# A change to a kernel

A Trainium2 kernel in raw Bass. Each change is traced through the code before it is run; then its result is given, and at the end why.

## The inputs

The reference program's inputs, by name, type and shape:

~~~text
x: float32 [8, 256, 256]
ctx_1024: float32 [8, 256, 256]
mask_Bx1xSxS2_if1: int32 [8, 1, 256, 256]
mask_BxSxS2_if1: int32 [8, 256, 256]
L0_xattn_wq: float32 [256, 256]
L0_xattn_bq: float32 [256]
L0_xattn_wk: float32 [256, 256]
L0_xattn_bk: float32 [256]
L0_xattn_wv: float32 [256, 256]
L0_xattn_bv: float32 [256]
L0_xattn_wo: float32 [256, 256]
L0_xattn_bo: float32 [256]
L0_ffn_W1: float32 [8, 256, 1024]
L0_ffn_b1: float32 [8, 1024]
L0_ffn_W2: float32 [8, 1024, 256]
L0_ffn_b2: float32 [8, 256]
L0_ffn_Wr: float32 [256, 8]
L0_ffn_br: float32 [8]
L1_ffn_w_gate: int32 [768, 256]
L1_ffn_w_up: int32 [768, 256]
L1_ffn_w_down: int32 [256, 768]
L2_xattn_Wq: float32 [256, 256]
L2_xattn_Wkv: float32 [512, 256]
L2_xattn_Wo: float32 [256, 256]
L2_ffn_Wg: float32 [256, 8]
L2_ffn_bg: float32 [8]
L2_ffn_W1: float32 [8, 256, 1024]
L2_ffn_b1: float32 [8, 1024]
L2_ffn_W2: float32 [8, 1024, 256]
L2_ffn_b2: float32 [8, 256]
L3_xattn_Wq: float32 [256, 256]
L3_xattn_bq: float32 [256]
L3_xattn_Wk: float32 [256, 256]
L3_xattn_bk: float32 [256]
L3_xattn_Wv: float32 [256, 256]
L3_xattn_bv: float32 [256]
L3_xattn_Wo: float32 [256, 256]
L3_xattn_bo: float32 [256]
L3_ffn_g_info: float32 [12, 2, 256]
L3_ffn_W_qkv: float32 [256, 768]
L3_ffn_W_proj: float32 [256, 256]
L3_ffn_b_proj: float32 [256]
~~~

## The kernel

This version passes the check below. Parts that the changes do not touch are left out, as marked.

~~~python
from contextlib import ExitStack
import numpy as np
import concourse.bass as bass
from concourse import mybir
F32 = mybir.dt.float32
BF16 = mybir.dt.bfloat16
I32 = mybir.dt.int32
U32 = mybir.dt.uint32
ALU = mybir.AluOpType
ACT = mybir.ActivationFunctionType
AX = mybir.AxisListType
P = 128
B, S, D = 8, 256, 256
TOK = B * S
NT = TOK // P
# ... lines 16 to 21 left out
BIG = 1.0e30
# ... lines 23 to 27 left out
E = 8
# ... lines 29 to 46 left out
    def sb(self, name, shape, dt=F32):
        return self.ctx.enter_context(self.nc.sbuf_tensor(f"{self.name}_{name}", shape, dt))
    def ps(self, name, shape, dt=F32):
        return self.ctx.enter_context(self.nc.psum_tensor(f"{self.name}_{name}", shape, dt))
    def sem(self, name):
        self.sems.append(self.ctx.enter_context(self.nc.semaphore(f"{self.name}_{name}")))
        return self.sems[-1]
# ... lines 54 to 58 left out
class RowStats:
# ... lines 60 to 81 left out
    def root(self, act, g):
# ... lines 83 to 87 left out
        nc.scalar.activation(self.std[:, a:z], self.mv[:, a:z, 1], ACT.Sqrt, bias=self.epst[:, 0:1]).then_inc(self.rooted, 1)
# ... lines 89 to 91 left out
def picked_attention(nc, name, x, ident, ones, rstd, mean, evens, scale, w, ctxT, mask, ahead):
    U, HALF = B * STEPS, PER_QT
    NY = U // HALF
    with Scope(nc, name) as s:
# ... lines 96 to 100 left out
        xn, xnT, kvT = s.sb("xn", [P, 2, QT, D]), s.sb("xnT", [P, 2, DC, S]), s.sb("kvT", [P, 2, DC, S])
# ... lines 102 to 151 left out
        gn_set, gs_set, rooted, e_in, e_turned, e_set, e_out, c_done, f_done, r_done, flagged, step = (
# ... lines 153 to 219 left out
        def _(pe):
# ... lines 221 to 307 left out
            def out_project(y):
# ... lines 309 to 311 left out
                nc.tensor.matmul(psX[:, 1, :], ident[:], x[:, y, :], start=False, stop=True).then_inc(out_ps, 1)
# ... lines 313 to 400 left out
            nc.tensor.transpose(psE[0:2, 0:P], ends[:], ident[:]).then_inc(e_turned, 1)
# ... lines 402 to 405 left out
            nc.tensor.transpose(psF[0:4 * NT, 0:P], col[:].rearrange("p f t -> p (f t)"), ident[:]).then_inc(f_done, 1)
        @block.gpsimd
        def _(pool):
# ... lines 409 to 423 left out
            def pick(u):
# ... lines 425 to 427 left out
                nc.gpsimd.tensor_tensor(prob[:, u % 4, :, :], expd[:, u % 2, :, :], rest[:, u % 2, :, :], ALU.subtract).then_inc(picked, 1)
# ... lines 429 to 440 left out
        def _(act):
# ... lines 442 to 449 left out
            def read_x(b):
# ... lines 451 to 453 left out
                nc.scalar.activation(xnT[:, b % 2, :, :], made[:], ACT.Copy).then_inc(xT_ev, 1)
            def read_q(b, e):
# ... lines 456 to 458 left out
                for c in range(DC):
                    last = nc.scalar.activation(q2[:, b % 2, e, c, :], made[:, c, :], ACT.Identity, bias=bq2[:, e, c:c + 1],
                                                scale=qscale[:, e:e + 1])
# ... lines 462 to 481 left out
            def copy_scores(u):
# ... lines 483 to 485 left out
                nc.scalar.activation(raw_sc[:, u % 2, :, :], sc[u % 2][:], ACT.Copy).then_inc(raw_set, 1)
            def exponents(u):
                act.wait_ge(max_done, u + 1)
                nc.scalar.activation(nmax[:, u % 2, :], top8[:, u % 2, :, 0], ACT.Copy, scale=-1.0).then_inc(nmax_set, 1)
# ... lines 490 to 510 left out
            def copy_transposes(u):
# ... lines 512 to 514 left out
                nc.scalar.activation(probT[:, u % 2, :, :, :].rearrange("p k e q -> p (k e q)"),
                                     psT[u % 2][:].rearrange("p k e q -> p (k e q)"), ACT.Copy).then_inc(pT_done, 1)
            def widen_sums(y):
# ... lines 518 to 520 left out
                nc.scalar.activation(rinv[:], inv[:].unsqueeze(2).to_broadcast([P, H, DK]), ACT.Copy).then_inc(rinv_set, 1)
            def read_sums(y):
# ... lines 523 to 525 left out
                nc.scalar.activation(rT[:].rearrange("p c n -> p (c n)"), psX[:, 0, :], ACT.Copy).then_inc(rT_done, 1)
            def read_out(y):
                act.wait_ge(out_ps, y + 1)
                nc.scalar.activation(x[:, y, :], psX[:, 1, :], ACT.Copy).then_inc(x_done, 1)
# ... lines 530 to 545 left out
            def ahead_normalise(g):
# ... lines 547 to 553 left out
                for t in range(QT):
                    last = nc.scalar.activation(a_xn[:, t, :], x[:, QT * g + t, :], ACT.Identity, bias=a_offset[:, g % 2, t:t + 1],
                                                scale=a_rstd[:, g % 2, t:t + 1])
# ... lines 557 to 563 left out
            def ahead_read_x(g):
# ... lines 565 to 567 left out
                nc.scalar.activation(a_xT[:], made[:], ACT.Copy).then_inc(a_xT_ev, 1)
            def ahead_read_q(g):
# ... lines 570 to 576 left out
                nc.scalar.activation(a_sq[:], made[:], ACT.Square, scale=scale).then_inc(a_q_ev, 1)
            def ahead_read_k(g):
# ... lines 579 to 581 left out
                nc.scalar.activation(a_k[:, g % 2, 2, :, :], made[:], ACT.Copy).then_inc(a_k_ev, 1)
# ... lines 583 to 667 left out
        def _(dve):
# ... lines 669 to 720 left out
            def then(ins):
                n_steps[0] += 1
                ins.then_inc(step, 1)
                dve.wait_ge(step, n_steps[0])
# ... lines 725 to 733 left out
            nc.vector.tensor_scalar(qscale[:], even[:, 0:2], scale, None, ALU.mult)
            for e in range(2):
                last = nc.vector.tensor_scalar(bq2[:, e, :], Bc["bq"][:], even[:, e:e + 1], scale, ALU.mult, ALU.mult)
# ... lines 737 to 767 left out
            nc.vector.scalar_tensor_tensor(out=t2[:], in0=reg[:], scalar=BIG, in1=sim[:], op0=ALU.mult, op1=ALU.add)
            then(nc.vector.scalar_tensor_tensor(out=t1[:], in0=reg[:], scalar=-BIG, in1=sim[:], op0=ALU.mult, op1=ALU.add))
# ... lines 770 to 774 left out
            nc.vector.tensor_scalar(end_by[:], ident[0:2, 0:2], end[:, 0:1], None, ALU.mult).then_inc(e_set, 1)
# ... lines 776 to 782 left out
            then(nc.vector.tensor_tensor(t1[:], col[:, 0, :], reg[:], ALU.subtract))
            then(nc.vector.tensor_scalar(col[:, 1, :], col[:, 0, :], -1.0, 1.0, ALU.mult, ALU.add))
            nc.vector.tensor_scalar(col[:, 2, :], col[:, 1, :], -BIG, None, ALU.mult)
            nc.vector.tensor_scalar(col[:, 3, :], t1[:], -BIG, None, ALU.mult).then_inc(c_done, 1)
            dve.wait_ge(f_done, 1)
            nc.vector.tensor_copy(rows[:], psF[0:4 * NT, 0:P]).then_inc(r_done, 1)
def paired_attention(nc, name, x, ident, rstd, mean, evens, scale, w, o_at, ctxT=None, rope=None, groups=None, kv_at=None, x_in=None, store=None, made_at=None, route=None):
    NQ, LATE = 4 * B, 5
    LAST = NQ + (11 if route is None else 14)
    with Scope(nc, name) as s:
# ... lines 793 to 798 left out
        xn = s.sb("xn", [P, 2, QT, D]) if made_at is None else None
# ... lines 800 to 835 left out
        bank = [s.ps(f"bank{g}", [P, 2, S]) for g in range(8)]
# ... lines 837 to 972 left out
        def _(pe):
# ... lines 974 to 982 left out
            def busy(out, n):
                keep_busy(nc, out[:].rearrange("p e n -> p (e n)"), ident, n)
            def x_turned(b):
# ... lines 986 to 989 left out
                for c in range(DC):
                    for t in range(QT):
                        mm = nc.tensor.transpose(out[:, c, t * P:t * P + P], xn[:, b % 2, t, c * P:c * P + P], ident[:])
# ... lines 993 to 1041 left out
            def maxima_turned(b):
                out = take("nm", b)
                pe.wait_ge(max_done, 16 * (b + 1))
                for c in range(DC):
                    for qt in range(QT):
                        mm = nc.tensor.transpose(out[:, c, qt * P:qt * P + P], nm[:, b % 2, qt, c, :], ident[:])
# ... lines 1048 to 1077 left out
            def rows_turned(g):
                out = take("fx", g)
                pe.wait_ge(xc_set, g + 1)
                for c in range(DC):
                    for t in range(QT):
                        mm = nc.tensor.transpose(out[:, c, t * P:t * P + P], xc[:, t, c * P:c * P + P], ident[:])
# ... lines 1084 to 1100 left out
            def register_turns(b):
                out = take("rt", b)
                pe.wait_ge(rg_prob, b + 1)
                for kc in range(QT):
                    mm = nc.tensor.transpose(out[:, 0, kc * RG:kc * RG + RG], rg_p[:, kc * P:kc * P + P], ident[0:RG, 0:RG])
# ... lines 1106 to 1172 left out
        def _(pool):
            def normalise(b):
# ... lines 1175 to 1178 left out
                for t in range(QT):
                    n = b * QT + t
                    last = nc.gpsimd.tensor_scalar(xn[:, b % 2, t, :], x[:, n, :], nmean[:, n:n + 1], rstd[:, n:n + 1],
                                                   ALU.add, ALU.mult)
                last.then_inc(x_norm, 1)
            def add_bias(b):
                if "bo" in Br:
                    if made_at is None:
                        pool.wait_ge(x_norm, b + 1)
                    nc.gpsimd.tensor_tensor(x[:, b * QT:b * QT + QT, :], x[:, b * QT:b * QT + QT, :],
                                            Br["bo"][:].unsqueeze(1).to_broadcast([P, QT, D]), ALU.add).then_inc(bo_in, 1)
            def turn(b):
                pool.wait_ge(q_shuf, b + 1)
                nc.gpsimd.tensor_tensor(qf[:, b % 2, :, :], qf[:, b % 2, :, :], cosT[:].unsqueeze(1).to_broadcast([P, DC, S]), ALU.mult)\
                    .then_inc(q_cos, 1)
                nc.gpsimd.tensor_tensor(turned[:, b % 2, :, :], turned[:, b % 2, :, :],
                                        sinT[:].unsqueeze(1).to_broadcast([P, DC, S]), ALU.mult).then_inc(q_sin, 1)
# ... lines 1196 to 1217 left out
            def register_queries(b):
# ... lines 1219 to 1221 left out
                for c in range(DC):
                    for e in range(2):
                        ins = nc.gpsimd.tensor_tensor(rg_q[:, c, e:H:2, :], qd[:, b % 2, e, c, 0:REG].unsqueeze(1).to_broadcast([P, H // 2, REG]),
                                                      rg_sel[:, c, e:H:2].unsqueeze(2).to_broadcast([P, H // 2, REG]), ALU.mult)
# ... lines 1226 to 1263 left out
        def _(act):
            def read_x(b):
# ... lines 1266 to 1271 left out
                nc.scalar.activation(xnT[:, b % 2, :, :], bank_of("xT", b)[:], ACT.Copy).then_inc(xT_ev, 1)
            def read_q(b):
# ... lines 1274 to 1279 left out
                if "bq" in Bc:
                    for c in range(DC):
                        last = nc.scalar.activation(qf[:, b % 2, c, :], src[:, c, :], ACT.Identity, bias=bqs[:, c:c + 1], scale=scale)
                else:
                    last = nc.scalar.activation(qf[:, b % 2, :, :], src[:], ACT.Copy, scale=scale)
                last.then_inc(q_ev, 1)
            def read_k(b):
# ... lines 1287 to 1292 left out
                if "bk" in Bc:
                    for c in range(DC):
                        last = nc.scalar.activation(kf[:, b % 2, c, :], src[:, c, :], ACT.Identity, bias=Bc["bk"][:, c:c + 1], scale=1.0)
                else:
                    last = nc.scalar.activation(kf[:, b % 2, :, :], src[:], ACT.Copy)
# ... lines 1298 to 1305 left out
            def read_values(y):
# ... lines 1307 to 1309 left out
                nc.scalar.activation(oraw[:, y % 2, :, :], bank_of("pv", y)[:], ACT.Copy).then_inc(o_ev, 1)
            def register_exp(b):
# ... lines 1312 to 1314 left out
                nc.scalar.activation(rg_e[:], bank_of("rs", b)[0:RG, 0, :], ACT.Exp, bias=rg_nmax[:, 0:1],
                                     accum_out=rg_sum[:, 0:1]).then_inc(rg_exp, 1)
            def read_rows(g):
# ... lines 1318 to 1320 left out
                nc.scalar.activation(xcT[:], bank_of("fx", g)[:], ACT.Copy).then_inc(fx_ev, 1)
            def register_read(b):
# ... lines 1323 to 1325 left out
                nc.scalar.activation(rg_pT[:].rearrange("p k m -> p (k m)"), bank_of("rt", b)[:, 0, 0:QT * RG], ACT.Copy).then_inc(rg_read, 1)
            def register_half(b):
# ... lines 1328 to 1330 left out
                nc.scalar.activation(rg_x[:, b % 3, :, :], bank_of("rf", b)[:, 0, 0:DC * REG].rearrange("p (c r) -> p c r", c=DC), ACT.Copy,
                                     scale=0.5).then_inc(rg_half, 1)
# ... lines 1333 to 1335 left out
            if "bq" in Bc:
                nc.scalar.activation(bqs[:], Bc["bq"][:], ACT.Copy, scale=scale).then_inc(bqs_set, 1)
# ... lines 1338 to 1369 left out
        def _(dve):
# ... lines 1371 to 1451 left out
            def row_moments(g):
# ... lines 1453 to 1460 left out
                for t in range(QT):
                    n = QT * g + t
                    dve.wait_ge(r_moments, n + 1)
                    last = nc.vector.tensor_scalar(xc[:, t, :], x[:, n, :], mv[:, n, 0:1], None, ALU.subtract)
# ... lines 1465 to 1529 left out
        self.sem, self.base = sem, 0
def moe(nc, dma, name, k_top, x, ident, rstd, c, route, br, table, rows_x, rows_y):
    NB, KT = moe_blocks(k_top), k_top * NT
    rows_y = rows_y[0:P + KT * P + NB * P, :]
    with Scope(nc, name) as s:
# ... lines 1535 to 1539 left out
        xn = s.sb("xn", [P, NT, D])
# ... lines 1541 to 1546 left out
        nb, nb_end, first = s.sb("nb", [P, E]), s.sb("nb_end", [P, E]), s.sb("first", [P, E])
# ... lines 1548 to 1566 left out
        w_in, x_norm, eps_set, rooted, off_set, step, hot_done, ranked, exp_in, exp_out = (
            s.sem(n) for n in ("w_in", "x_norm", "eps_set", "rooted", "off_set", "step", "hot_done", "ranked", "exp_in", "exp_out"))
# ... lines 1569 to 1578 left out
        def _(sp):
            sp.dma_start(br_sb[:], br).then_inc(w_in, 16)
            for g in range(4):
                sp.wait_ge(x_norm, 4 * (g + 1))
                sp.dma_start(rows_x[4 * g * P:4 * (g + 1) * P, :].rearrange("(t p) d -> p t d", p=P), xn[:, 4 * g:4 * g + 4, :])\
# ... lines 1584 to 1592 left out
        def _(pe):
            def turn(j):
# ... lines 1595 to 1597 left out
                for c_ in range(DC):
                    mm = nc.tensor.transpose(psX[:, c_ * P:c_ * P + P], xs[:, j % 4, c_ * P:c_ * P + P], ident[:])
# ... lines 1600 to 1623 left out
            nc.tensor.matmul(sums[:, 0:KT * E], c["before"][:], hot_rows, start=True, stop=True)
# ... lines 1625 to 1631 left out
            keep_busy(nc, psX[:], ident, 4)
# ... lines 1633 to 1642 left out
        def _(act):
            def gelu(j):
# ... lines 1645 to 1647 left out
                for f in range(FC):
                    if f % 4 == 0:
                        act.wait_ge(h_done, 2 * j + f // 4 + 1)
                    nc.scalar.activation(hT[:, p, f, :], psH[2 * p + f // 4][:, f % 4, :], ACT.Gelu,
                                         bias=wt1[:, p, ROW_B1 + f:ROW_B1 + f + 1]).then_inc(g_done, 1)
            act.wait_ge(eps_set, 1)
            nc.scalar.activation(std[:], mv[:, :, 1], ACT.Sqrt, bias=epst[:, 0:1]).then_inc(rooted, 1)
            nc.scalar.activation(warm[:], epst[:], ACT.Exp)
            act.wait_ge(off_set, 1)
            for t in range(NT):
                nc.scalar.activation(xn[:, t, :], x[:, t, :], ACT.Identity, bias=offset[:, t:t + 1], scale=rstd[:, t:t + 1]).then_inc(x_norm, 1)
# ... lines 1659 to 1710 left out
        def _(dve):
            n_steps = [0]
            def then(ins):
                n_steps[0] += 1
                ins.then_inc(step, 1)
                dve.wait_ge(step, n_steps[0])
# ... lines 1717 to 1735 left out
            then(nc.vector.tensor_tensor(lg[:], lg_raw[:], rstd[:].unsqueeze(2).to_broadcast([P, NT, E]), ALU.mult))
            dve.wait_ge(w_in, 16)
            then(nc.vector.tensor_tensor(lg[:], lg[:], br_sb[:].unsqueeze(1).to_broadcast([P, NT, E]), ALU.add))
# ... lines 1739 to 1744 left out
            if k_top == 1:
                nc.vector.tensor_tensor(lg2[:], lg[:], top[:, :, 0:1].to_broadcast([P, NT, E]),
                                        ALU.subtract).then_inc(exp_in, 1)
            else:
                nc.vector.tensor_tensor(lg2[:, :, 0], top[:, :, 1], top[:, :, 0], ALU.subtract).then_inc(exp_in, 1)
# ... lines 1750 to 1752 left out
            for k in range(k_top):
                ins = nc.vector.tensor_tensor(hot[:, k, :, :], c["iota"][:, 0:E].unsqueeze(1).to_broadcast([P, NT, E]),
                                              idf[:, k, :].unsqueeze(2).to_broadcast([P, NT, E]), ALU.is_equal)
# ... lines 1756 to 1765 left out
            then(nc.vector.tensor_tensor(first[:], nb_end[:], nb[:], ALU.subtract))
            then(nc.vector.tensor_scalar(first[:], first[:], float(P), None, ALU.mult))
            then(nc.vector.tensor_tensor(ge[:], c["iota"][:, 0:NB].unsqueeze(2).to_broadcast([P, NB, E]),
                                         nb_end[:].unsqueeze(1).to_broadcast([P, NB, E]), ALU.is_ge))
# ... lines 1770 to 1777 left out
            then(nc.vector.tensor_tensor(pos[:], incl[:], tot[:].rearrange("p n e -> p e n"), ALU.subtract))
            then(nc.vector.tensor_tensor(pos[:], sums[:, 0:KT * E].rearrange("p (n e) -> p e n", e=E), pos[:], ALU.add))
            then(nc.vector.tensor_tensor(pos[:], pos[:], first[:].unsqueeze(2).to_broadcast([P, E, KT]), ALU.add))
# ... lines 1781 to 1787 left out
            then(nc.vector.tensor_tensor(at_b1, c["iota"][:, 0:NB].unsqueeze(1).to_broadcast([P, KT, NB]),
                                         blk[:].unsqueeze(2).to_broadcast([P, KT, NB]), ALU.is_equal))
            then(nc.vector.tensor_tensor(at_b0, at_b1, tile_no[:].unsqueeze(2).to_broadcast([P, KT, NB]), ALU.mult))
            nc.vector.tensor_scalar(at_b1, at_b1, c["lane"][:, 0:1], None, ALU.mult).then_inc(at_set, 1)
            for n in range(0, KT, CUT):
                nc.vector.tensor_tensor(at_r[:, n:n + CUT, :], c["iota"][:, 0:P].unsqueeze(1).to_broadcast([P, CUT, P]),
                                        rank[:, n:n + CUT].unsqueeze(2).to_broadcast([P, CUT, P]), ALU.is_equal).then_inc(at_set, 1)
# ... lines 1795 to 1826 left out
    for p in range(2):
        for counted in (w1_in, w2_in, rows_out):
            counted[p].base += 16 * ((NB + 1 - p) // 2)
    for p in range(4):
# ... lines 1831 to 1837 stand in the diff
def alignment(nc, x, ident, rstd, mean, consts, ctx, ctxT, dist, kv_w, k_at, kv_at):
    with Scope(nc, "dtw") as s:
        ctx_sb = s.sb("ctx", [P, NT, D])
# ... lines 1841 to 1847 left out
        xn = s.sb("xn", [P, 2, QT, D])
        xm2, xsq = s.sb("xm2", [P, 2, DC, S]), s.sb("xsq", [P, 2, DC, S])
        aT = s.sb("aT", [P, 4, DC, S])
# ... lines 1851 to 1858 stand in the diff
        via, v, dv = s.sb("via", [P, 2, SLOTS]), s.sb("v", [P, 2, 1 + SLOTS]), s.sb("dv", [P, SLOTS])
        pick_top, pick = s.sb("pick_top", [B, 2, S]), s.sb("pick", [P, 2, SLOTS])
        entry, mine = s.sb("entry", [B, CH]), s.sb("mine", [P, CH])
# ... lines 1862 to 1868 stand in the diff
        psS = [s.ps(f"psS{i}", [P, 512]) for i in range(2)]
        psG, psU, psE, psA = [psT[0], psT[1], psS[0], psS[1]], psB[0], psB[1], psD
        ends_ps = psE[:, 0:2 * QT * B].rearrange("p (k q b) -> p k q b", k=2, q=QT)
        ctx_in, tab_in = s.sem("ctx_in"), s.sem("tab_in")
        a_in, dd_out = [s.sem(f"a_in{p}") for p in range(4)], [s.sem(f"dd_out{p}") for p in range(2)]
        d_first, d_second = [s.sem(f"d_first{k}") for k in range(KB)], s.sem("d_second")
# ... lines 1875 to 1882 stand in the diff
        e_done, e_read, sides_set, laid, spread, added = (
            s.sem(n) for n in ("e_done", "e_read", "sides_set", "laid", "spread", "added"))
        kv_w_in, kv_ps, kv_ev, vd_one = (s.sem(n) for n in ("kv_w_in", "kv_ps", "kv_ev", "vd_one"))
# ... lines 1886 to 1889 left out
        def _(sp):
# ... lines 1891 to 1900 left out
            sp.dma_start(down_at[:], consts["down_at"]).then_inc(tab_in, 16)
            for b in range(B):
                if b >= 1 and b + 3 < B:
                    load(b + 3)
                sp.wait_ge(dd_done, b + 1)
                sp.dma_start(dist[b, :, :].rearrange("(t p) j -> p t j", p=P), d2[:, b % 2, :, :]).then_inc(dd_out[b % 2], 16)
            for p in range(2):
# ... lines 1908 to 1917 stand in the diff
            for i, b in enumerate(KV_ORDER):
                sp.wait_ge(kv_ev, 3 * (i + 1))
                sp.dma_start(kv_at[b, :, 4 * S:], vd[:, i % 2, :, :, :].rearrange("p t h m -> p (t h m)")).then_inc(kv_out[i % 2], 16)
# ... lines 1921 to 1926 left out
        def _(pe):
            def turn(b):
# ... lines 1929 to 1932 left out
                for c in range(DC):
                    for t in range(QT):
                        mm = nc.tensor.transpose(psT[b % 2][:, c * S + t * P:c * S + t * P + P],
                                                 xn[:, b % 2, t, c * P:c * P + P], ident[:])
                mm.then_inc(t_done, 1)
            def distances(b):
# ... lines 1939 to 1942 left out
                for t in range(QT):
                    for c in range(DC):
                        mm = nc.tensor.matmul(psD[b % 2][:, t, :], aT[:, b % 4, c, t * P:t * P + P], xm2[:, b % 2, c, :],
# ... lines 1946 to 1950 left out
                for c in range(DC):
                    mm = nc.tensor.matmul(psB[b % 2][:, 0:S], consts["ones"][:], xsq[:, b % 2, c, :], start=(c == 0),
                                          stop=(c == DC - 1))
                mm.then_inc(b_ps, 1)
            turn(0)
            for b in range(B):
# ... lines 1957 to 1969 stand in the diff
                if i >= 4:
                    pe.wait_ge(a_again[i - 4], 16)
                if i >= 2:
# ... lines 1973 to 1987 left out
            for n, c in enumerate(range(CH - 1, 0, -1)):
# ... lines 1989 to 1991 left out
                nc.tensor.matmul(psG[g % 4][0:B, n % 2 * S:n % 2 * S + S], consts["chunk_of"][:, c * B:c * B + B],
                                 dv[:, LAG * c:LAG * c + S], start=True, stop=True).then_inc(top_ps, 1)
            pe.wait_ge(walked, CH - 1)
            nc.tensor.matmul(psU[:, 0:CH], consts["batch_rows"][:], entry[:], start=True, stop=True).then_inc(entry_ps, 1)
            pe.wait_ge(spot_set, 2)
            for k in range(2):
                for q in range(QT):
                    mm = nc.tensor.matmul(ends_ps[:, k, q, :], spots[:, k, q * 8:q * 8 + 8, :].rearrange("p c r -> p (c r)"),
                                          consts["batch_of"][:], start=True, stop=True)
            mm.then_inc(e_done, 1)
            for b in range(B):
# ... lines 2003 to 2005 left out
                for t in range(QT):
                    for q in range(QT):
                        mm = nc.tensor.matmul(psA[b % 2][:, t, :], on[:, b % 2, q, t * P:t * P + P],
# ... lines 2009 to 2011 left out
        def _(pool):
            for b in range(B):
# ... lines 2014 to 2017 left out
                for t in range(QT):
                    n = b * QT + t
                    ins = nc.gpsimd.tensor_scalar(xn[:, b % 2, t, :], x[:, n, :], nmean[:, n:n + 1], rstd[:, n:n + 1],
                                                  ALU.add, ALU.mult)
                ins.then_inc(x_norm, 1)
# ... lines 2023 to 2030 stand in the diff
            nc.gpsimd.memset(v[:, :, 0:1], 0.0).then_inc(col_set, 1)
            nc.gpsimd.memset(entry[:, CH - 1:CH], TOP - S + 0.5).then_inc(col_set, 1)
            nc.gpsimd.memset(vd[:].rearrange("p i t h m -> p (i t h m)"), 1.0).then_inc(vd_one, 1)
        @block.scalar
        def _(act):
            def squares(b):
# ... lines 2037 to 2040 left out
                nc.scalar.activation(xsq[:, b % 2, :, :].rearrange("p c n -> p (c n)"), psT[b % 2][:], ACT.Square)\
                    .then_inc(sq_done, 1)
            def row_norms(b):
# ... lines 2044 to 2046 left out
                nc.scalar.activation(bb[:, b % 2, :], psB[b % 2][:, 0:S], ACT.Copy).then_inc(b_read, 1)
# ... lines 2048 to 2055 left out
            for b in range(B + 1):
# ... lines 2057 to 2061 left out
                        nc.scalar.activation(junk[:, n % 2, :], ctx_sb[:, n, :], ACT.Square,
                                             accum_out=aa[:, n:n + 1]).then_inc(aa_done, 1)
                    row_norms(b)
                if b + 1 < B:
# ... lines 2066 to 2076 stand in the diff
                act.wait_ge(kv_ps, 3 * i + 1)
                nc.scalar.activation(kx[:, i % 2, 0, :, :], psD[i % 2][:], ACT.Copy).then_inc(kv_ev, 1)
                act.wait_ge(kv_ps, 3 * i + 2)
                nc.scalar.activation(kx[:, i % 2, 1, :, :].rearrange("p c n -> p (c n)"), psT[i % 2][:], ACT.Copy).then_inc(kv_ev, 1)
# ... lines 2081 to 2083 left out
                for t in range(QT):
                    last = nc.scalar.activation(vd[:, i % 2, t, :, 0:DK],
                                                psB[i % 2][:, t * D:t * D + D].rearrange("p (h d) -> p h d", d=DK), ACT.Copy)
                last.then_inc(kv_ev, 1)
            act.wait_ge(e_read, 1)
            for b in range(B):
                if b >= 2:
                    act.wait_ge(laid, b - 1)
                for q in range(QT):
                    for k, sign in enumerate((-4.0, 4.0)):
                        ins = nc.scalar.activation(side[k][:, b % 2, q, :], consts["down"][:], ACT.Relu, bias=ends[:, k, q, b:b + 1],
                                                   scale=sign)
                ins.then_inc(sides_set, 1)
        @block.vector
        def _(dve):
            def minus_two(b):
# ... lines 2100 to 2102 left out
                nc.vector.tensor_scalar(xm2[:, b % 2, :, :].rearrange("p c n -> p (c n)"), psT[b % 2][:], -2.0, None,
# ... lines 2104 to 2116 left out
            stats.moments(dve, 1)
            minus_two(0)
            for b in range(B):
# ... lines 2120 to 2126 stand in the diff
                if t == S // 2:
# ... lines 2128 to 2139 stand in the diff
                done[0] += 1
                ins.then_inc(chain, 1)
                dve.wait_ge(chain, done[0])
            def flat(t):
                return t.rearrange("p r j -> p (r j)")
            down = consts["down"]
            above, above_left, beside = r[:, 0:WB, 2:], r[:, 0:WB, 1:1 + SLOTS], r[:, 1:1 + WB, 1:1 + SLOTS]
            dve.wait_ge(step, SLOTS)
            dve.wait_ge(tab_in, 16)
            dve.wait_ge(col_set, 5)
            nc.vector.tensor_tensor(dg[:, :, 1:], above_left, above, ALU.is_le)
            then(nc.vector.tensor_tensor(left[:, :, 1:], above, above_left, ALU.min))
            nc.vector.tensor_tensor(left[:, :, 1:], left[:, :, 1:], beside, ALU.is_gt)
            then(nc.vector.scalar_tensor_tensor(out=uz[:, :, 1:], in0=dg[:, :, 1:], scalar=0.75,
                                                in1=down_at[:].unsqueeze(1).to_broadcast([P, CH, SLOTS]), op0=ALU.mult, op1=ALU.add))
            then(nc.vector.tensor_tensor_scan(flat(uz[:]), flat(left[:]), flat(uz[:]), 0.0, ALU.mult, ALU.max))
            then(nc.vector.tensor_copy(v[:, 0, 1:], uz[:, 0, 1:]))
            for n in range(1, CH):
                old = v[:, (n - 1) % 2, :]
                then(nc.vector.tensor_tensor(via[:, 0, :], old[:, 0:SLOTS], dg[:, n, 1:], ALU.mult))
                then(nc.vector.tensor_tensor(via[:, 1, :], via[:, 0, :], old[:, 1:], ALU.max))
# ... lines 2161 to 2167 stand in the diff
                    dve.wait_ge(walked, n)
                nc.vector.scalar_tensor_tensor(out=pick_top[:, c % 2, :], in0=down[0:B, :], scalar=entry[:, c:c + 1],
                                               in1=psG[n // 2 % 4][0:B, n % 2 * S:n % 2 * S + S], op0=ALU.is_ge, op1=ALU.mult,
                                               accum_out=entry[:, c - 1:c]).then_inc(walked, 1)
            dve.wait_ge(entry_ps, 1)
            nc.vector.scalar_tensor_tensor(out=mine[:], in0=psU[:, 0:CH], scalar=1.0, in1=consts["chunk_is"][:], op0=ALU.mult,
                                           op1=ALU.mult, accum_out=u[:, CH:CH + 1]).then_inc(inner, 1)
            for n in range(CH - 1, -1, -1):
                dve.wait_ge(inner, CH - n)
                nc.vector.scalar_tensor_tensor(out=pick[:, n % 2, :], in0=down_at[:], scalar=u[:, n + 1:n + 2], in1=du[:, n, :],
                                               op0=ALU.is_ge, op1=ALU.mult, accum_out=u[:, n:n + 1]).then_inc(inner, 1)
            dve.wait_ge(inner, CH + 1)
            for k in range(2):
                nc.vector.tensor_tensor(spots[:, k, :, :], u[:, k:k + CH].unsqueeze(1).to_broadcast([P, CH, CH]),
                                        consts["chunk_is"][:].unsqueeze(2).to_broadcast([P, CH, CH]), ALU.mult).then_inc(spot_set, 1)
# ... lines 2183 to 2189 left out
            for b in range(B):
# ... lines 2191 to 2193 left out
                nc.vector.scalar_tensor_tensor(out=on[:, b % 2, :, :], in0=side[0][:, b % 2, :, :], scalar=1.0,
                                               in1=side[1][:, b % 2, :, :], op0=ALU.min, op1=ALU.min).then_inc(laid, 1)
# ... lines 2196 to 2201 left out
def gated_ffn(nc, name, x, ident, rstd, mean, w_gate, w_up, w_down, k_at, kv_at, rope, evens):
    with Scope(nc, name) as s:
# ... lines 2204 to 2209 left out
        xn, xnT = s.sb("xn", [P, 2, QT, D]), s.sb("xnT", [P, 2, DC, S])
# ... lines 2211 to 2241 left out
        def _(pool):
            pool.wait_ge(wave_in, 48)
            for b in range(B):
                pool.wait_ge(k_in[b % 2], 16 * (b // 2 + 1))
                for w, wave in enumerate((cosT, sinT)):
                    nc.gpsimd.tensor_tensor(kx[:, b % 2, w, :, :], kx[:, b % 2, w, :, :], wave[:].unsqueeze(1).to_broadcast([P, DC, S]),
# ... lines 2248 to 2258 left out
        def _(pe):
            def up(b, p, again):
                pe.wait_ge(x_norm, b + 1)
                pe.wait_ge(t_read, b)
                for c in range(DC):
                    for t in range(QT):
                        mm = nc.tensor.transpose(psT[:, c * S + t * P:c * S + t * P + P], xn[:, p, t, c * P:c * P + P], ident[:])
                mm.then_inc(t_done, 1)
                if not again:
                    keep_busy(nc, psG[0][:], ident, 1)
# ... lines 2269 to 2290 left out
            keep_busy(nc, psG[0][:], ident, 2)
# ... lines 2292 to 2307 left out
        def _(act):
# ... lines 2309 to 2317 left out
            nc.scalar.activation(W["u"][:].rearrange("p c n -> p (c n)"), raw["u"][:].rearrange("p c n -> p (c n)"), ACT.Copy, scale=QSCALE)\
# ... lines 2319 to 2326 left out
        def _(dve):
            def normalise(b, p, again):
                if again:
                    dve.wait_ge(t_done, b - 1)
                for t in range(QT):
                    ins = nc.vector.tensor_scalar(xn[:, p, t, :], x[:, b * QT + t, :], mean[:, bass.ds(b * QT + t, 1)],
                                                  rstd[:, bass.ds(b * QT + t, 1)], ALU.subtract, ALU.mult)
# ... lines 2334 to 2382 left out
def program(nc, t, out):
    with Scope(nc, "all") as s:
        x = s.sb("x", [P, NT, D])
        ident = s.sb("ident", [P, P])
        rstd, mean = s.sb("rstd", [P, NT]), s.sb("mean", [P, NT])
        consts = {"before": s.sb("before", [P, P]), "ones": s.sb("ones", [P, P]), "iota": s.sb("iota", [P, S]),
                  "lane": s.sb("lane", [P, 1]), "down": s.sb("down", [P, S]), "shift": s.sb("shift", [P, P]),
                  "outside": s.sb("outside", [P, 1]), "chunk_of": s.sb("chunk_of", [P, P]), "chunk_is": s.sb("chunk_is", [P, CH]),
# ... lines 2391 to 2396 left out
        first, rest = s.sem("first_rows"), s.sem("rest")
        tiles, all_in = RowStats.FIRST, 16 * (1 + len(consts))
        def load_rest(queue):
            queue.dma_start(x[:, tiles:, :], t["x"].rearrange("b (t p) d -> p (b t) d", p=P)[:, tiles:, :]).then_inc(rest, 16)
            for n, a in consts.items():
                queue.dma_start(a[:], t[f"c_{n}"]).then_inc(rest, 16)
        def load_first(queue):
            queue.dma_start(x[:, 0:tiles, :], t["x"].rearrange("b (t p) d -> p (b t) d", p=P)[:, 0:tiles, :]).then_inc(first, 16)
            queue.dma_start(ident[:], t["c_ident"]).then_inc(first, 16)
# ... lines 2406 to 2409 left out
        paired_attention(nc, "l0a", x, ident, rstd, mean, t["c_even"], DK ** -0.5,
                         weights("L0_", {k: k for k in ("wq", "wk", "wv", "wo", "bq", "bk", "bv", "bo")}), o_at, ctxT=t["ctxT"],
                         x_in=(first, rest, all_in, load_first, load_rest), route={**route, "wr": t["L0_wr"]})
        moe(nc, dma, "l0f", 1, x, ident, rstd, consts, route, t["L0_br"], (t["L0_table1"], t["L0_table2"]), rows_x, rows_y)
        dist = nc.dram_tensor("dist", (B, S, S), F32, kind="Internal").ap()
        k_at, kv_at = (nc.dram_tensor(n, (B, P, m * S), F32, kind="Internal").ap() for n, m in (("k_at", 4), ("kv_at", 8)))
        alignment(nc, x, ident, rstd, mean, {**consts, "down_at": t["c_down_at"]}, t["ctx"], t["ctxT"], dist,
                  (t["L2_wk"], t["L2_wk_pairs"], t["L2_wv"]), k_at, kv_at)
        gated_ffn(nc, "l1f", x, ident, rstd, mean, t["L1_gate"], t["L1_up"], t["L1_down"], k_at, kv_at, (t["c_cos"], t["c_sin"]), t["c_even"])
        paired_attention(nc, "l2a", x, ident, rstd, mean, t["c_even"], 1.0,
                         weights("L2_", {k: k for k in ("wq", "wo")}), o_at, rope=(t["c_cos"], t["c_sin"]), kv_at=kv_at,
                         route={**route, "wr": t["L2_wr"]})
        moe(nc, dma, "l2f", 2, x, ident, rstd, consts, route, t["L2_br"], (t["L2_table1"], t["L2_table2"]), rows_x, rows_y)
# ... lines 2423 to 2426 left out
        picked_attention(nc, "l3a", x, ident, consts["ones"], rstd, mean, t["c_even"], DK ** -0.5,
# ... lines 2428 to 2430 left out
        paired_attention(nc, "l3f", x, ident, rstd, mean, t["c_even"], DK ** -0.5, w, o_at, groups=flags, store=out,
                         made_at=(q_at, key_at, v_at))
def kernel(**inputs):
# ... lines 2434 to 2442 left out
    col_of = np.arange(SLOTS)[None, :] - LAG * (np.arange(P)[:, None] // B)
    arrays = {
# ... lines 2445 to 2452 left out
        "c_outside": c(np.where(np.arange(P) < B, np.float32(BIG), np.float32(0)).reshape(P, 1)),
# ... lines 2454 to 2518 left out
~~~

## The check

Each version is built for the chip and then run in the instruction-level simulator with its race detector on. The run must end, and the outputs must be finite and agree with the reference within bounds. A version can fail by a data race, a semaphore race, a deadlock, NaN or inf, wrong values, a read of memory that it has not written, or a refusal by the build. The simulator fills memory that was never written with NaN and refuses most reads of bytes that still belong to an earlier tile. The race detector takes semaphore waits and drains, with what follows from them, as order. Queue order serves between TensorE's matmuls and transposes, except in the row-tile case below; on another engine it does not order a compute instruction's write after an earlier compute instruction's read, whatever the distance. It also counts as data races, when nothing orders them, two engines on one PSUM bank and 32-partition quadrant, reads included; two matmuls from different row tiles of one tiling mode into one bank and quadrant; and two Pool instructions in which different Q7 cores both read or both write the same 16 partitions, the cores being counted from each operand's start partition. A wait on an engine's compute instruction covers its earlier compute instructions. Most reads of SBUF or PSUM bytes last written under another tensor's name are refused, padding included.

## Change 1, to the kernel above

~~~diff
--- before.py
+++ after.py
@@ -1831,7 +1831,7 @@
         rows_in[p].base += 16 * ((NB + 3 - p) // 4)
 KB = 16
 WB = S // KB
-LAG = 3
+LAG = 2
 SLOTS = S + LAG * (KB - 1)
 CH = 16
 TOP = 512.0
@@ -1851,8 +1851,8 @@
         bb = s.sb("bb", [P, 2, S])
         d2 = s.sb("d2", [P, 2, QT, S])
         junk = s.sb("junk", [P, 2, D])
-        d = s.sb("d", [P, WB, SLOTS])
-        near = s.sb("near", [P, 2, WB])
+        d = s.sb("d", [P, 1 + WB, SLOTS])
+        near = s.sb("near", [P, 2, 1 + WB])
         r = s.sb("r", [P, 1 + WB, 2 + SLOTS])
         left, dg, uz = (s.sb(n, [P, CH, 1 + SLOTS]) for n in ("left", "dg", "uz"))
         down_at = s.sb("down_at", [P, SLOTS])
@@ -1862,7 +1862,7 @@
         u = s.sb("u", [P, CH + 1])
         spots = s.sb("spots", [P, 2, CH, CH])
         ends = s.sb("ends", [P, 2, QT, B])
-        du, side, on = d, (xn, xsq), xm2
+        du, side, on = d[:, 1:, :], (xn, xsq), xm2
         psT = [s.ps(f"psT{i}", [P, 512]) for i in range(2)]
         psD = [s.ps(f"psD{i}", [P, QT, S]) for i in range(2)]
         psB = [s.ps(f"psB{i}", [P, 512]) for i in range(2)]
@@ -1875,8 +1875,8 @@
         x_norm, t_done, m2_done, sq_done, b_ps, b_read, d_ps, d2_done, cut, dd_done, aa_done = (
             s.sem(n) for n in ("x_norm", "t_done", "m2_done", "sq_done", "b_ps", "b_read", "d_ps",
                                "d2_done", "cut", "dd_done", "aa_done"))
-        corner, pad_set, near_set, step, moved, passed = (
-            s.sem(n) for n in ("corner", "pad_set", "near_set", "step", "moved", "passed"))
+        corner, pad_set, near_set, step, moved = (
+            s.sem(n) for n in ("corner", "pad_set", "near_set", "step", "moved"))
         col_set = s.sem("col_set")
         chain, row_set, top_ps, walked, entry_ps, inner, spot_set = (
             s.sem(n) for n in ("chain", "row_set", "top_ps", "walked", "entry_ps", "inner", "spot_set"))
@@ -1908,10 +1908,10 @@
                 sp.wait_ge(dd_out[p], 16 * (B // 2))
             sp.wait_ge(pad_set, 1)
             for k in range(KB):
-                sp.dma_start(d[B * k:B * k + B, :, LAG * k:LAG * k + S // 2], dist[:, WB * k:WB * k + WB, 0:S // 2])\
+                sp.dma_start(d[B * k:B * k + B, 1:, LAG * k:LAG * k + S // 2], dist[:, WB * k:WB * k + WB, 0:S // 2])\
                     .then_inc(d_first[k], 16)
             for k in range(KB):
-                sp.dma_start(d[B * k:B * k + B, :, LAG * k + S // 2:LAG * k + S], dist[:, WB * k:WB * k + WB, S // 2:S])\
+                sp.dma_start(d[B * k:B * k + B, 1:, LAG * k + S // 2:LAG * k + S], dist[:, WB * k:WB * k + WB, S // 2:S])\
                     .then_inc(d_second, 16)
             for t, a in zip(kv_sb, kv_w):
                 sp.dma_start(t[:], a.rearrange("(c p) n -> p c n", p=P)).then_inc(kv_w_in, 16)
@@ -1957,13 +1957,13 @@
                 if b + 1 < B:
                     turn(b + 1)
                 distances(b)
+            for p in range(2):
+                nc.tensor.matmul(psS[p][:, 0:SLOTS], ident[:], consts["outside"][:].to_broadcast([P, SLOTS]), start=True, stop=False,
+                                 skip_group_check=True)
             for t in range(LAG, SLOTS):
                 pe.wait_ge(step, t - LAG + 1)
-                if t >= LAG + 2:
-                    pe.wait_ge(passed, t - LAG - 1)
-                nc.tensor.matmul(psS[t % 2][:, 0:1], consts["shift"][:], r[:, WB, 2 + t - LAG:3 + t - LAG],
-                                 start=True, stop=True).then_inc(moved, 1)
-            pe.wait_ge(passed, SLOTS - LAG)
+                nc.tensor.matmul(psS[t % 2][:, t:t + 1], consts["shift"][:], r[:, WB, 2 + t - LAG:3 + t - LAG], start=False,
+                                 stop=(t >= SLOTS - 2), skip_group_check=True).then_inc(moved, 1)
             pe.wait_ge(kv_w_in, 48)
             pe.wait_ge(dd_done, B)
             for i, b in enumerate(KV_ORDER):
@@ -2023,8 +2023,9 @@
                 if b == 1:
                     nc.gpsimd.memset(d[:], 0.0).then_inc(pad_set, 1)
                 if b == 3:
+                    nc.gpsimd.memset(near[:], BIG).then_inc(corner, 1)
                     nc.gpsimd.memset(r[:], BIG).then_inc(corner, 1)
-            pool.wait_ge(corner, 1)
+            pool.wait_ge(corner, 2)
             nc.gpsimd.memset(r[0:B, 0, 1:2], 0.0).then_inc(corner, 1)
             for t in (left, dg, uz):
                 nc.gpsimd.memset(t[:, :, 0:1], 0.0).then_inc(col_set, 1)
@@ -2066,11 +2067,6 @@
                     squares(b + 1)
                 if b:
                     roots(b - 1)
-            act.wait_ge(corner, 2)
-            for t in range(LAG, SLOTS):
-                act.wait_ge(moved, t - LAG + 1)
-                nc.scalar.activation(r[:, 0, 2 + t:3 + t], psS[t % 2][:, 0:1], ACT.Identity,
-                                     bias=consts["outside"][:, 0:1], scale=1.0).then_inc(passed, 1)
             for i in range(B):
                 if i >= 2:
                     act.wait_ge(kv_out[i % 2], 32 * (i // 2))
@@ -2120,7 +2116,7 @@
                 if b + 1 < B:
                     minus_two(b + 1)
                 squared(b)
-            dve.wait_ge(corner, 2)
+            dve.wait_ge(corner, 3)
             for t in range(SLOTS):
                 if t % LAG == 0 and t // LAG < KB:
                     dve.wait_ge(d_first[t // LAG], 16)
@@ -2128,12 +2124,15 @@
                     dve.wait_ge(d_second, 16 * KB)
                 if t:
                     dve.wait_ge(step, t)
-                nc.vector.tensor_tensor(near[:, t % 2, :], r[:, 1:1 + WB, 1 + t], r[:, 0:WB, 1 + t], ALU.min)\
+                nc.vector.tensor_tensor(near[:, t % 2, 1:], r[:, 1:1 + WB, 1 + t], r[:, 0:WB, 1 + t], ALU.min)\
                     .then_inc(near_set, 1)
                 dve.wait_ge(near_set, t + 1)
                 if t >= LAG:
-                    dve.wait_ge(passed, t - LAG + 1)
-                nc.vector.tensor_tensor_scan(r[:, 1:1 + WB, 2 + t], near[:, t % 2, :], d[:, :, t], r[:, 0, 2 + t:3 + t],
+                    dve.wait_ge(moved, t - LAG + 1)
+                    above_first = psS[t % 2][:, t:t + 1]
+                else:
+                    above_first = r[:, 0, 2 + t:3 + t]
+                nc.vector.tensor_tensor_scan(r[:, 0:1 + WB, 2 + t], near[:, t % 2, :], d[:, :, t], above_first,
                                              ALU.min, ALU.add).then_inc(step, 1)
             done = [0]
             def then(ins):
@@ -2161,7 +2160,7 @@
                 then(nc.vector.tensor_tensor_scan(v[:, n % 2, 1:], left[:, n, 1:], via[:, 1, :], 0.0, ALU.mult, ALU.max))
             exits = v[:, (CH - 1) % 2, :]
             nc.vector.tensor_tensor(dv[:], exits[:, 1:], exits[:, 0:SLOTS], ALU.subtract).then_inc(row_set, 1)
-            then(nc.vector.tensor_tensor(du[:], uz[:, :, 1:], uz[:, :, 0:SLOTS], ALU.subtract))
+            then(nc.vector.tensor_tensor(du, uz[:, :, 1:], uz[:, :, 0:SLOTS], ALU.subtract))
             for n, c in enumerate(range(CH - 1, 0, -1)):
                 dve.wait_ge(top_ps, min(n + 2 - n % 2, CH - 1))
                 if n:
~~~

### Trace

1. The hunks, in order.
   - `LAG` goes 3 to 2, so `SLOTS` = 256 + 2·15 = 286 (was 301). Every tile sized by `SLOTS` shrinks.
   - `d` becomes [P, 17, 286] and `near` becomes [P, 2, 17].
   - `du` becomes the view `d[:, 1:, :]`.
   - Semaphore `passed` is dropped.
   - SP's two DMA families write rows `1:` of `d`.
   - PE gains two wide matmuls into `psS[0]` and `psS[1]`. Each step's matmul then accumulates into column t of `psS[t % 2]`.
   - Pool gains a memset of `near`, so `corner` reaches 3.
   - ACT loses its copy loop, with its waits on `corner` and `moved`.
   - DVE waits `corner` 3 and `moved`. It scans 17 elements into `r[:, 0:1 + WB, 2 + t]`, with its initial value from PSUM.
   - `du[:]` becomes `du`.

2. Shapes under LAG 2. For k = 15 the second DMA half covers columns 30+128 to 30+256 = 286, the end of `d`. The destination `d[8k:8k+8, 1:, ...]` is [8, 16, 128] and so is the source. `dv[:, LAG * c:LAG * c + S]` ends at 286 for c = 15. `du` is [P, 16, 286], matching `uz[:, :, 1:]`, and `du[:, n, :]` slices a view. The host's `col_of` also uses `LAG`. `d` goes from 16·301·4 = 19264 to 17·286·4 = 19448 bytes, while `left`, `dg`, `uz` and `r` shrink, so space falls overall.

3. Can DVE read `d` before its DMA? At even t, `dve.wait_ge(d_first[t // LAG], 16)` runs: t = 0 takes k = 0, t = 2 takes k = 1, t = 30 takes k = 15. Chunk k starts at column 2k, so columns below it still hold the memset zero and no DMA touches them. At t = 128, `d_second` is awaited to 16·KB, and its lowest column is 128. Row 0 of `d` is written only by Pool's `memset(d[:], 0.0)`; SP waits `pad_set`, and DVE's wait on `d_first[0]` follows from that. Closed.

4. Pool and `corner`. The memset of `near` gives 1, that of `r` gives 2, and `pool.wait_ge(corner, 2)` needs both. The corner cell memset gives 3. DVE's wait for 3 cannot be met by a subset. Element 0 of both `near` slots is therefore BIG before DVE's first scan, and DVE rewrites only `1:`. No `corner` waiter with the old count remains in the printed lines.

5. Is the scan's arithmetic the same? Element 0 gives min(BIG, above_first) + 0 = above_first, stored in `r[:, 0, 2 + t]`, where ACT used to store it. Element 1 then computes min(near, above_first) + d, as before. Partitions below 8 hold BIG from `outside`; values near BIG absorb small distances in fp32, so the cap at BIG does not distort a real path cost. For t = 0 and 1, `above_first` is `r[:, 0, 2 + t]`, BIG from the memset, read and rewritten by one instruction. The corner zero at column 1 is never overwritten, since outputs start at column 2.

6. Is the delay right? Chunk k's column j is slot j + 2k, and chunk k−1's is two slots earlier. Matmul t moves `r[:, WB, 2 + t - LAG]`, column t, which scan t−2 wrote. It waits `step` ≥ t−1, which is scan t−2 finished. At t = 2 it waits 1; at t = 150, 149; at t = 285, 284. Scan t waits `moved` ≥ t−1, and matmul t is the (t−1)th increment: 1 for t = 2, 149 for t = 150, 284 for t = 285. No cycle: scan t needs matmul t, which needs scan t−2.

7. Do PE and DVE meet in a bank? `psS[p]` is [P, 512] fp32, one bank of 2 KiB, and the eight tensors of `psT`, `psD`, `psB` and `psS` fill eight banks. While scan t reads bank t % 2, matmul t+1 may run, in the other bank. Matmul t+2 returns to the same bank, but waits `step` ≥ t+1, which is scan t complete. Before scan t starts, matmul t is complete by `moved`, and so are the earlier PE instructions, the wide ones included. No collision at t = 2, 150 or 285.

8. Accumulation. The Trainium skill's PSUM page says that the first matmul clears the bits of its whole bank and sets those it writes, and that a later one without the flag adds where the bit is set. The wide matmul covers columns 0 to 285 of each bank with `outside`, by the identity. Column t then gets exactly one addition, from matmul t. Nothing else restarts either bank during the loop. The sum outside + shifted row equals the old `Identity` with bias. N = 286 is within 512. The last matmuls, t = 284 (bank 0) and 285 (bank 1), carry `stop`. Does reading mid-group break anything? The same page allows a synchronised read of a partial sum, and `skip_group_check=True` names a group check; its definition is not printed.

9. Is a PSUM column legal as the scan's initial value? It is a [P, 1] pointer scalar. The PSUM page's limit of one PSUM tensor input excludes pointer scalars, and the VectorE page mentions `tensor_tensor_scan` with a pointer scalar in PSUM as a form the compiler back end does not check. The two tensor inputs `near` and `d` lie in SBUF and start at partition 0. DVE may read PSUM. The moving operand `outside` broadcast with step 0 is a free-dimension read of SBUF by PE; `outside` is among the constants loaded into SBUF at the program's start, like `shift`. Closed so far as the printed text decides.

10. DVE against itself. `near[:, t % 2, 1:]` is rewritten at t after scan t−2 read it; `dve.wait_ge(step, t)` covers scan t−1 and earlier. The read of `r[:, 0:WB, 1 + t]`, row 0 included, follows scan t−1 by the same wait. Scan t reads `near` after `near_set` ≥ t+1. PE's read of column t (matmul t) or t+1 (matmul t+1) is disjoint from scan t's writes in column t+2.

11. What the removed waits guarded. PE's `passed, SLOTS - LAG` ensured that ACT had read the last `psS`. The kv matmuls are read back by ACT from `psD`, `psT` and `psB`, not `psS`. `psG` reuses `psS` for the top rows. Its matmuls read `dv`, which DVE writes after `dve.wait_ge(step, SLOTS)`, so every scan's read is over; the wait at line 1987 is left out. ACT's kv loop waits `kv_ps` from PE, which has by then passed `step` 284. `du` is written after `step, SLOTS`, so the scans' reads of `d` are ordered.

12. Weighing. No fault came out. The riskiest new access is DVE's read of `psS[t % 2][:, t:t + 1]` inside an open group. `dve.wait_ge(moved, t - LAG + 1)` orders it after its write, and `pe.wait_ge(step, t - LAG + 1)` with two alternating banks keeps PE off that bank. The remaining doubt is the acceptance of the open group and the PSUM initial value. The forecast is a pass.

Verdict before the run: it passes the check (chance of passing: 84 in 100).

### Result

The version passed the check. It also gave the right result on a Trainium2 chip.

## Why change 1 passed

A near version failed with a data race:

~~~text
PsumBankConflict: PSUM bank conflict (core 0): Activation READ(dtw_psS0) and the earlier PE WRITE(dtw_psS0) both use PSUM bank 6, partitions 0-31, and nothing orders them: the earlier instruction is PE instruction #1740 and engine Activation is only synchronized with PE instructions through #1739.
Prior Instruction I-4968 :  PE Matmult wait:S[dtw_step]>=2 out=[dt.float32@dtw_psS0_set+3:[[512, 128], [1, 1]]] in=[dt.float32@dtw_r_set+4611:[[4896, 128], [1, 1]], dt.float32@all_shift_set:[[128, 128], [1, 128]]] start_tensor_calc=False stop_tensor_calc=False tile_size=(128, 128) tile_position=(0, 0)  update:S[dtw_moved]++1
[cut]
~~~

From that version to this one (the hunks that bear on the fault; 8 others are left out):

~~~diff
--- before.py
+++ after.py
@@ -1958,11 +1958,11 @@
                     turn(b + 1)
                 distances(b)
-            nc.tensor.matmul(psS[0][:, 0:SLOTS], ident[:], consts["outside"][:].to_broadcast([P, SLOTS]), start=True, stop=False,
-                             skip_group_check=True)
+            for p in range(2):
+                nc.tensor.matmul(psS[p][:, 0:SLOTS], ident[:], consts["outside"][:].to_broadcast([P, SLOTS]), start=True, stop=False,
+                                 skip_group_check=True)
             for t in range(LAG, SLOTS):
                 pe.wait_ge(step, t - LAG + 1)
-                nc.tensor.matmul(psS[0][:, t:t + 1], consts["shift"][:], r[:, WB, 2 + t - LAG:3 + t - LAG], start=False,
-                                 stop=(t == SLOTS - 1), skip_group_check=True).then_inc(moved, 1)
-            pe.wait_ge(passed, SLOTS - LAG)
+                nc.tensor.matmul(psS[t % 2][:, t:t + 1], consts["shift"][:], r[:, WB, 2 + t - LAG:3 + t - LAG], start=False,
+                                 stop=(t >= SLOTS - 2), skip_group_check=True).then_inc(moved, 1)
             pe.wait_ge(kv_w_in, 48)
             pe.wait_ge(dd_done, B)
@@ -2067,8 +2068,4 @@
                 if b:
                     roots(b - 1)
-            act.wait_ge(corner, 2)
-            for t in range(LAG, SLOTS):
-                act.wait_ge(moved, t - LAG + 1)
-                nc.scalar.activation(r[:, 0, 2 + t:3 + t], psS[0][:, t:t + 1], ACT.Copy).then_inc(passed, 1)
             for i in range(B):
                 if i >= 2:
@@ -2128,13 +2125,13 @@
                 if t:
                     dve.wait_ge(step, t)
-                if t > LAG:
-                    dve.wait_ge(passed, t - LAG)
-                nc.vector.tensor_tensor(near[:, t % 2, :], r[:, 1:1 + WB, 1 + t], r[:, 0:WB, 1 + t], ALU.min)\
+                nc.vector.tensor_tensor(near[:, t % 2, 1:], r[:, 1:1 + WB, 1 + t], r[:, 0:WB, 1 + t], ALU.min)\
                     .then_inc(near_set, 1)
                 dve.wait_ge(near_set, t + 1)
                 if t >= LAG:
                     dve.wait_ge(moved, t - LAG + 1)
-                first = psS[0][:, t:t + 1] if t >= LAG else r[:, 0, 2 + t:3 + t]
-                nc.vector.tensor_tensor_scan(r[:, 1:1 + WB, 2 + t], near[:, t % 2, :], d[:, :, t], first,
+                    above_first = psS[t % 2][:, t:t + 1]
+                else:
+                    above_first = r[:, 0, 2 + t:3 + t]
+                nc.vector.tensor_tensor_scan(r[:, 0:1 + WB, 2 + t], near[:, t % 2, :], d[:, :, t], above_first,
                                              ALU.min, ALU.add).then_inc(step, 1)
             done = [0]
~~~

The easiest break is DVE's scan reading `psS[t % 2][:, t:t + 1]` while PE works ahead in PSUM. Matmul t+1 waits only for `step` t, which scan t−1 supplies, so it may run during scan t; with two banks it writes the other one. Matmul t+2 returns to scan t's bank but waits for `step` t+1, so scan t is over. `dve.wait_ge(moved, t - LAG + 1)` orders the read after its own matmul.

The near version kept every column in `psS[0]`. The PE write in its message waits `dtw_step` >= 2 at offset 3, so it is t = 3. ACT was synchronized only through the preceding PE instruction, which fits its copy of column 2, behind `act.wait_ge(moved, t - LAG + 1)`. The message prints no ACT column, so column 2 is likely. Separate columns did not help: the PSUM page's rule, and the message's, goes by bank and quadrant.

By the code, DVE's scan had the same exposure there (not run as a reported pair). This version removes ACT's copy by widening the scan to 17 elements, and alternates banks for the read that remains. In the kernel before the change, `pe.wait_ge(passed, t - LAG - 1)` held PE back from a bank until ACT had read it.

The trace in hindsight. The forecast was right. Step 7 decided it: bank parity, plus the wait of matmul t+2 on `step` t+1, closes for DVE's read the kind of bank conflict that the near version hit with ACT's read, which is gone here. One sentence of step 1 is false: not every tile sized by `SLOTS` shrinks, since `d` gains a row and grows from 19264 to 19448 bytes, as step 2 counts. It does not touch the verdict. Recounted: matmul t's `step` wait is 1, 149 and 284 at t = 2, 150 and 285, and `d` is 19448 bytes. Step 11 rested partly on left-out lines before the `psG` matmuls, and step 8 left the definition of `skip_group_check` open. The result settles the doubts kept in step 12: the check accepts the open accumulation group and the PSUM initial value, and the chip gave the right result with them.

To carry over. When a consumer starts reading PSUM directly while TensorE keeps writing later columns, check which bank the next matmul can reach before the read ends: distinct columns of one bank and quadrant still conflict, and alternating two banks is enough only if the second-next matmul waits for that read.
